# A change to a kernel

A Trainium2 kernel in raw Bass. Each change is traced through the code before it is run; then its result is given, and at the end why.

## The inputs

From the reference program:

~~~python
kernel_name = 'mk_conv_seq_d2_conv_nchw96_d1e003'
~~~

The reference program's inputs, by name, type and shape:

~~~text
x: float32 [16, 96, 64, 64]
L0_conv_fc1_w: float32 [96, 96]
L0_conv_fc1_b: float32 [96]
L0_conv_fc1_s: float32 [96]
L0_conv_fc1_t: float32 [96]
L0_conv_ew: float32 [192, 192]
L0_conv_eb: float32 [192]
L0_conv_es: float32 [192]
L0_conv_et: float32 [192]
L0_conv_fc2_w: float32 [96, 192]
L0_conv_fc2_b: float32 [96]
L0_conv_fc2_s: float32 [96]
L0_conv_fc2_t: float32 [96]
L1_conv_w1: float32 [576, 96]
L1_conv_g1: float32 [576]
L1_conv_b1: float32 [576]
L1_conv_m1: float32 [576]
L1_conv_v1: float32 [576]
L1_conv_wd: float32 [576, 1, 3, 3]
L1_conv_gd: float32 [576]
L1_conv_bd: float32 [576]
L1_conv_md: float32 [576]
L1_conv_vd: float32 [576]
L1_conv_w2: float32 [96, 576]
L1_conv_g2: float32 [96]
L1_conv_b2: float32 [96]
L1_conv_m2: float32 [96]
L1_conv_v2: float32 [96]
~~~

## The kernel

This version passes the check below. Parts that the changes do not touch are left out, as marked.

~~~python
import concourse.bass as bass
from concourse import mybir
from contextlib import ExitStack
B, C, H, W = 16, 96, 64, 64
WS = 8
NODES = WS * WS
O = 2 * C
KN = 8
HID = 576
FULL, HALF = HID // 128, HID % 128
PAIRS = (H // WS) * (W // WS) // 2
CHUNKS = H // WS
PPC = PAIRS // CHUNKS
CW = WS * W
STRIP = 16
STRIPS = H // STRIP
SLOTS = PAIRS // STRIPS
TAPS = 9
MISC = 3
PADW = W + 2
ONE128 = 128
NPAIRS, NSTRIPS = B * PAIRS, B * STRIPS
def valid(v, n):
    return not isinstance(v, int) or 0 <= v < n
FC1_AT = {5: (0, 7), 6: (1, 0), 13: (1, 1), 14: (1, 2), 21: (1, 3), 22: (1, 4), 29: (1, 5), 30: (1, 6)}
SSQ_AT = {2: (0, 5), 3: (0, 6), 6: (0, 7), 10: (1, 0), 18: (1, 1), 19: (1, 2), 22: (1, 3), 26: (1, 4)}
FC1_FIRST = {16: (1, 0), 17: (1, 1), 19: (1, 2), 20: (1, 3), 22: (1, 4), 29: (1, 5), 30: (1, 6)}
SSQ_FIRST = {17: (1, 0), 18: (1, 1), 20: (1, 2), 22: (1, 3), 26: (1, 4)}
NORMS_AT = 7
INV_AT = {8: 0}
ROWS_AT = 9
XN_AT = {11: 0, 12: 1, 13: 2, 14: 3}
W1_AT = {-1: [(0, 0), (0, 1)], 0: [(0, 2), (1, 0)], 1: [(1, 1), (1, 2)], 2: [(2, 0), (2, 1), (2, 2)],
         3: [(3, 0), (3, 1), (3, 2)], 4: [(4, 0), (4, 1)]}
TAP0_AT = {4: [2], 5: [4]}
TAP0_LATE = {0: [0], 1: [1], 4: [3]}
RELU2_AT = {6: [0], 7: [1], 10: [2], 11: [3, 4]}
W2_AT = {12: 0, 14: 1, 15: 2, 16: 3}
TAP_COUNTS = [5, 4, 5, 5, 5, 5, 6, 5]
ORDER = ('ssq', 'fc1', 'inv', 'fc2', 'w1', 'w2')
ADD_AT = {o + 1: q for o, q in W2_AT.items() if q % 2 == 1}
STORE_AT = {o + 2: q for o, q in W2_AT.items() if q % 2 == 1}
FIRST = [(g, k) for k in range(1, TAPS) for g in (0, 1)]
SECOND = [(g, k) for k in range(1, TAPS) for g in (2, 3, 4)]
TAP_AT = {2 + n: (FIRST + SECOND)[sum(TAP_COUNTS[:n]):sum(TAP_COUNTS[:n + 1])]
          for n in range(SLOTS)}
def w1_slot(gr, m):
    return next(o for o, parts in W1_AT.items() if (gr, m) in parts)
def due_in(table, b, p):
    found = []
    for o in sorted(table, reverse=True):
        if (p - o) % SLOTS == 0:
            k = (p - o) // SLOTS - 2
            if valid(STRIPS * b + k, NSTRIPS):
                found.append((o, k % STRIPS, STRIPS * b + k, table[o]))
    return found
def misc_jobs(b, p):
    jobs = []
# ... lines 59 to 62 left out
    first = isinstance(b, int) and b < 0
# ... lines 64 to 68 left out
    if q in INV_AT and valid(bi, B):
        jobs.append(("inv", bi, c0 + INV_AT[q]))
    if p % 4 == 1:
        bc, c = (b, (p - 5) // 4) if p >= 5 else (b - 1, CHUNKS - 1)
        if valid(bc, B):
            jobs.append(("fc2", bc, c))
    for _, t, s, fours in due_in(W2_AT, b, p):
        jobs.append(("w2", t, s, fours))
    for _, t, s, parts in due_in(W1_AT, b, p):
        jobs += [("w1", t, s, part) for part in parts]
    jobs.sort(key=lambda job: ORDER.index(job[0]))
    return jobs
PART_STARTS = (0.25, 0.5, 0.75)
def part_of(jobs, part):
    return [k for k in range(len(jobs)) if sum(k >= f * len(jobs) for f in PART_STARTS) == part]
def jobs_in(b, upto=PAIRS):
    return sum(len(misc_jobs(b, p)) for p in range(16 if b < 0 else 0, upto))
PER_IMAGE = jobs_in(1)
BEFORE = {-1: 0, 0: jobs_in(-1)}
# ... lines 88 to 91 left out
def jobs_before(b):
    return BEFORE[b] if isinstance(b, int) else BEFORE[1] + (b - 1) * PER_IMAGE
def job_at(b, p, kind, which):
    n = 0
    for pp in range(16 if isinstance(b, int) and b < 0 else 0, PAIRS):
        for j in misc_jobs(b, pp):
            n += 1
            if pp == p and j[0] == kind and j[-1] == which:
                return jobs_before(b) + n
    raise AssertionError((b, p, kind, which))
def bank_of(b, p, k):
    if not isinstance(b, int):
        b = 1
    return (jobs_in(b, p) + k) % MISC
def bank_free(b, p, k):
    if not isinstance(b, int):
        b = 1
    i = jobs_in(b, p) + k
    if i >= MISC:
        return MISC
    backs = []
    for n in [] if b < 0 else [jobs_in(0), jobs_in(1)] if b == 1 else [jobs_in(b - 1)]:
        backs += [i + n - j for j in range(n) if j % MISC == i % MISC][-1:]
    return min(backs, default=i + 1)
def when(b, p, ago):
    p -= ago
    return (b, p) if p >= 0 else (b - 1, p + PAIRS)
def tap_number(s, g, k):
    k -= 1
    return s * 5 * (TAPS - 1) + (2 * k + g if g < 2 else 2 * (TAPS - 1) + 3 * k + g - 2) + 1
def due(count):
    return not isinstance(count, int) or count > 0
def build(nc, x, p97, p128, rows97, consts, consts128, consts16, out):
    f32, f16, u32 = mybir.dt.float32, mybir.dt.float16, mybir.dt.uint32
    ALU, ACT, AX = mybir.AluOpType, mybir.ActivationFunctionType, mybir.AxisListType
    ctx = ExitStack()
    with ctx:
        def sb(name, shape, dt=f32):
            return ctx.enter_context(nc.sbuf_tensor(name, shape, dt))
        def pb(name, shape):
            return ctx.enter_context(nc.psum_tensor(name, shape, f32))
        def sem(name):
            return ctx.enter_context(nc.semaphore(name))
# ... lines 135 to 147 left out
        zrow = sb("zrow", [128, W])
        expo = sb("expo", [128, 1])
        def col97(k):
            return w97[0:C, k:k + 1]
        fc1T = w97[0:C, 0:C]
        w1T = w97[0:C, C:C + HID]
# ... lines 154 to 166 left out
        LK = c16[:, 256:256 + KN * 128].rearrange("p (k m) -> p k m", k=KN)
# ... lines 168 to 177 left out
        rows_dram = nc.dram_tensor("rows_dram", [2, 4 * CW], f32, kind="Internal").ap()
# ... lines 179 to 183 left out
        VU = sb("VU", [128, 2, 2, O])
        MV = sb("MV", [128, 2, 2, (KN + 1) * NODES])
# ... lines 186 to 190 left out
        x1 = sb("x1", [C, H, W])
        hpad = sb("hpad", [128, 5, STRIP + 2, PADW])
# ... lines 193 to 207 left out
        misc_ready, misc_evac = sem("misc_ready"), sem("misc_evac")
        ysq_ready, pool_step, inv_ready, rows_stored, rows_loaded, xn_ready = (sem(n) for n in (
            "ysq_ready", "pool_step", "inv_ready", "rows_stored", "rows_loaded", "xn_ready"))
        xs_ready = sem("xs_ready")
        score_ready, top8_ready, idx_ready, a_ready, feat_ready = (sem(n) for n in (
            "score_ready", "top8_ready", "idx_ready", "a_ready", "feat_ready"))
        featT_ready, featT_evac, onehot_in, onehot_ready = (sem(n) for n in (
            "featT_ready", "featT_evac", "onehot_in", "onehot_ready"))
        vu_ready, vu_evac, gather_ready, self_ready, gelu_done, self_gelu = (sem(n) for n in (
            "vu_ready", "vu_evac", "gather_ready", "self_ready", "gelu_done", "self_gelu"))
        sp_passed, pool_passed, dve_passed = sem("sp_passed"), sem("pool_passed"), sem("dve_passed")
        hid_ready, tap0_done, tap_done, relu_done = (sem(n) for n in (
            "hid_ready", "tap0_done", "tap_done", "relu_done"))
        block = ctx.enter_context(nc.Block())
        def image_loop(eng, image, tail):
            image(-1, 16, PAIRS)
            image(0, 0, PAIRS)
            with eng.Fori(1, B - 2, 2) as b:
                image(b, 0, PAIRS)
                image(b + 1, 0, PAIRS)
            image(B - 1, 0, PAIRS)
            image(B, 0, tail)
        @block.sync
        def _(sp):
            xv = x.rearrange("b c row col -> b c (row col)")
            ov = out.rearrange("b c row col -> b c (row col)")
            def load_half(b, h):
                sp.dma_start(xin[:, h, :], xv[b, :, h * 4 * CW:(h + 1) * 4 * CW]).then_inc(xin_load[h], 16)
            sp.dma_start(w97[:, :], p97).then_inc(w97_load, 16)
            load_half(0, 0)
            sp.dma_start(w128[:, :], p128).then_inc(param_load, 16)
            sp.dma_start(r97[:, :], rows97).then_inc(param_load, 16)
            sp.dma_start(cst[:, :], consts).then_inc(param_load, 16)
            sp.dma_start(eye128[:, :], consts128).then_inc(param_load, 16)
            sp.dma_start(c16f[:, :], consts16).then_inc(param_load, 16)
            load_half(0, 1)
            def broadcast_norms(b, p, bi, h):
                n = 2 * bi + h
                fb, fp = when(b, p, ROWS_AT - 8)
                sp.wait_ge(misc_evac, job_at(fb, fp, "inv", 4 * h))
                sp.sem_inc(sp_passed, 1)
                sp.dma_start(rows_dram.rearrange("k (r n) -> (k r) n", n=128), norm_rows[:, :]).then_inc(rows_stored, 16)
                sp.wait_ge(rows_stored, 16 * (n + 1))
                sp.sem_inc(sp_passed, 1)
                if due(count := 4 * n):
                    sp.wait_ge(xn_ready, count)
                sp.sem_inc(sp_passed, 1)
                rows = invb[:, :, :].rearrange("p c n -> p (c n)")
                sp.dma_start(rows[0:C, :], rows_dram[0:1, :].to_broadcast([C, 4 * CW])).then_inc(rows_loaded, 16)
                sp.dma_start(rows[C:C + 1, :], rows_dram[1:2, :]).then_inc(rows_loaded, 16)
            def image(b, p0, p1):
                for p in range(p0, p1):
                    h = 1 if p < 16 else 0
                    if p % 16 == ROWS_AT and valid(b if h else b + 1, B):
                        broadcast_norms(b, p, b if h else b + 1, h)
                    if p in (1, 8) and valid(b, B) and valid(b + 1, B):
                        h = p // 8
                        if due(count := CHUNKS * b + 4 * h + 4):
                            sp.wait_ge(ysq_ready, count)
                        sp.sem_inc(sp_passed, 1)
                        load_half(b + 1, h)
                    for o, t, s, q in due_in(STORE_AT, b, p):
                        sp.wait_ge(out_sum[q // 2], 16 * (s + 1))
                        sp.sem_inc(sp_passed, 1)
                        c = 2 * t + q // 2
                        bs = b if p - o >= 2 * SLOTS else b - 1
                        sp.dma_start(ov[bs, :, c * CW:(c + 1) * CW], res[:, q // 2, :]).then_inc(
                            store_done[q // 2], 16)
            image_loop(sp, image, TAIL)
            for k in range(2):
                sp.wait_ge(store_done[k], 16 * NSTRIPS)
        @block.gpsimd
        def _(pool):
            pool.wait_ge(consts_ready, 2)
            xv = x.rearrange("b c row col -> b c (row col)")
            x1v = x1[:, :, :].rearrange("c row col -> c (row col)")
            def add_input(b, p, bc, c):
                pool.wait_ge(misc_evac, job_at(b, p, "fc2", c))
                pool.sem_inc(pool_passed, 1)
                nc.gpsimd.dma_start(x1v[:, c * CW:(c + 1) * CW], xv[bc, :, c * CW:(c + 1) * CW],
                                    accum_op=ALU.add).then_inc(x1_sum[c % 4], 16)
            def add_x1(b, p, o, t, s, q):
                fb, fp = when(b, p, 1)
                pool.wait_ge(misc_evac, job_at(fb, fp, "w2", q))
                pool.sem_inc(pool_passed, 1)
                c = 2 * t + q // 2
                nc.gpsimd.dma_start(res[:, q // 2, :], x1v[:, c * CW:(c + 1) * CW],
                                    accum_op=ALU.add).then_inc(out_sum[q // 2], 16)
            def inverse_norms(b, p, bi, h):
                n = 2 * bi + h
                fb, fp = when(b, p, 1)
                if due(count := job_at(fb, fp, "ssq", 4 * h + 3)):
                    pool.wait_ge(misc_evac, count)
                if due(count := 32 * n):
                    pool.wait_ge(rows_loaded, count)
                pool.sem_inc(pool_passed, 1)
                inv = norms[:, 0, :]
                nc.gpsimd.tensor_scalar(clamped[:, :], ssq[:, :], 1e-24, None, ALU.max).then_inc(pool_step, 1)
                pool.wait_ge(pool_step, 4 * n + 1)
                nc.gpsimd.tensor_tensor(inv, clamped[:, :], expo[:, 0:1].to_broadcast([128, 4 * PPC]),
                                        ALU.pow).then_inc(pool_step, 1)
                pool.wait_ge(pool_step, 4 * n + 2)
                nc.gpsimd.tensor_tensor(sqn[:, 0, :], ssq[:, :], inv, ALU.mult).then_inc(pool_step, 1)
                pool.wait_ge(pool_step, 4 * n + 3)
                nc.gpsimd.tensor_tensor(sqn[:, 1, :], sqn[:, 0, :], inv, ALU.mult).then_inc(pool_step, 1)
                pool.wait_ge(pool_step, 4 * n + 4)
                pool.sem_inc(pool_passed, 1)
                nc.gpsimd.tensor_scalar(norms[:, 1, :], sqn[:, 1, :], -0.5, None, ALU.mult).then_inc(inv_ready, 1)
            def stationary_copy(bi, c):
                pool.wait_ge(xn_ready, CHUNKS * bi + c + 1)
                if due(count := PPC * (CHUNKS * bi + c - 3)):
                    pool.wait_ge(score_ready, count)
                pool.sem_inc(pool_passed, 1)
                nc.gpsimd.tensor_copy(xs[0:C, c % 4, :], xn[0:C, c % 4, :]).then_inc(xs_ready, 1)
            def image(b, p0, p1):
                for p in range(p0, p1):
                    h = 1 if p < 16 else 0
                    bi = b if h else b + 1
                    if p % 16 == NORMS_AT and valid(bi, B):
                        inverse_norms(b, p, bi, h)
                    for o, t, s, q in due_in(ADD_AT, b, p):
                        add_x1(b, p, o, t, s, q)
                    if p % 16 in XN_AT and valid(bi, B):
                        stationary_copy(bi, 4 * h + XN_AT[p % 16])
                    if p % 4 == 1:
                        bc, c = (b, (p - 5) // 4) if p >= 5 else (b - 1, CHUNKS - 1)
                        if valid(bc, B):
                            add_input(b, p, bc, c)
            image_loop(pool, image, TAIL)
        @block.tensor
        def _(pe):
            def shared_job(b, p, k, job):
                n = jobs_before(b) + jobs_in(b if isinstance(b, int) else 1, p) + k
                if due(count := n - bank_free(b, p, k) + 1):
                    pe.wait_ge(misc_evac, count)
                ps = pmisc[bank_of(b, p, k)]
                kind = job[0]
# ... lines 345 to 363 left out
                elif kind == "fc2":
# ... lines 365 to 369 left out
                    for w in range(2):
                        nc.tensor.matmul(pw[:, :, w, :], fc2T[:, 1 + w, :], hc[:, :, 2, :], start=(w == 0),
                                         stop=False)
                    last = nc.tensor.matmul(ps[0:C, :].rearrange("p (q n) -> p q n", q=PPC), fc2T[:, 0, :],
                                            hc[:, :, 0:2, :].rearrange("p q win n -> p q (win n)"), start=False,
                                            stop=True)
                elif kind == "w1":
                    t, s, (gr, m) = job[1:]
                    if gr == 0 and m == 0:
                        for c in range(2 * t + 1 if t else 0, min(2 * t + 2, CHUNKS - 1) + 1):
                            pe.wait_ge(x1_sum[c % 4], 8 * (s - t) + 16 * (c // 4 + 1))
                    top = STRIP * t - 1
                    if gr < FULL:
                        r0, r1 = 6 * m, 6 * m + 6
                        lo, hi = max(top + r0, 0), min(top + r1, H)
                        o = (lo - top - r0) * W
                        last = nc.tensor.matmul(ps[:, o:o + (hi - lo) * W], w1T[:, gr * 128:(gr + 1) * 128],
                                                x1[:, lo:hi, :], start=True, stop=True)
                    else:
                        for u in range(2):
                            first = top + 8 * u + 5 * m
                            lo, hi = max(first, 0), min(first + 5, H)
                            o = (lo - first) * W
                            last = nc.tensor.matmul(ps[64 * u:64 * u + 64, o:o + (hi - lo) * W],
                                                    w1T[:, FULL * 128:HID], x1[:, lo:hi, :], start=True, stop=True)
                else:
                    t, s, q = job[1:]
                    par = t % 2
                    if q == 0:
                        if due(count := 5 * (s + 1)):
                            pe.wait_ge(relu_done, count)
                    for gr in range(FULL):
                        nc.tensor.matmul(ps[0:C, 0:4 * W], w2T[:, gr, :], acc[:, par, gr, q * 4 * W:(q + 1) * 4 * W],
                                         start=(gr == 0), stop=False)
                    last = nc.tensor.matmul(ps[0:C, 0:4 * W], w2T[:, FULL + q // 2, :],
                                            acc[:, par, FULL, (q % 2) * 4 * W:(q % 2 + 1) * 4 * W],
                                            start=False, stop=True)
                last.then_inc(misc_ready, 1)
            def pair(p):
                p %= PAIRS
                return p // PPC, (p % PPC) * 128
            def scores(b, P, p):
# ... lines 412 to 417 left out
                S = pscore[:, 0:NODES]
# ... lines 419 to 421 left out
                for w in range(2):
                    last = nc.tensor.matmul(S[64 * w:64 * w + 64, :], Imask, negI, start=False, stop=True)
                last.then_inc(score_ready, 1)
            def feature_transpose(P, p):
                if due(count := P + 1):
                    pe.wait_ge(feat_ready, count)
                if due(count := P - 2):
                    pe.wait_ge(self_gelu, count)
                if due(count := P):
                    pe.wait_ge(featT_evac, count)
                nc.tensor.matmul(pself[:, 256:320], feat[:, p % 2, :], I2,
                                 start=True, stop=True).then_inc(featT_ready, 1)
            def expand(P, p):
                if due(count := P + 1):
                    pe.wait_ge(featT_evac, count)
                if due(count := P):
                    pe.wait_ge(vu_evac, count)
                for k in range(KN):
                    last = nc.tensor.matmul(pone[:, k, :], LK[:, k, :], featT[:, p % 2, :], start=True, stop=True)
                last.then_inc(onehot_in, 1)
            def values(P, p):
                c, o = pair(p)
                if due(count := P + 1):
                    pe.wait_ge(onehot_ready, count)
                for w in range(2):
                    nodes = y[:, c, o + NODES * w:o + NODES * (w + 1)]
                    for k in range(2):
                        h = 64 * (w ^ k)
                        last = nc.tensor.matmul(pvu[h:h + 64, O * w:O * (w + 1)], nodes, wVU[:, k, :], start=True,
                                                stop=True)
                last.then_inc(vu_ready, 1)
            def gather(P, p, part):
                n = 3 * P + part
                if due(count := n - 1):
# ... lines 456 to 461 left out
                else:
                    for w in range(2):
                        last = nc.tensor.matmul(ps[64 * w:64 * w + 64, :], VU[:, r, w, ONE128:O], cols[w],
                                                start=True, stop=True)
                last.then_inc(gather_ready, 1)
            def self_full(P, p):
                r = p % 2
                if due(count := P):
                    pe.wait_ge(self_gelu, count)
                pe.wait_ge(featT_evac, P + 3 if not isinstance(P, int) else min(P + 3, NPAIRS))
                for w in range(2):
                    nc.tensor.matmul(pself[:, 64 * w:64 * w + 64], VU[:, r, w, 0:ONE128], MV[:, r, w, KN * NODES:],
                                     start=True, stop=True)
            def self_half(P, p):
                r = p % 2
                for w in range(2):
                    last = nc.tensor.matmul(pself[64 * w:64 * w + 64, 128:192], VU[:, r, w, ONE128:O],
                                            MV[:, r, w, KN * NODES:], start=True, stop=True)
                last.then_inc(self_ready, 1)
            pe.wait_ge(consts_ready, 1)
            def image(b, p0, p1):
                for p in range(p0, p1):
                    P = PAIRS * b + p
# ... lines 485 to 517 left out
        def _(act):
            def shared_evac(b, p, k, job):
                n = jobs_before(b) + jobs_in(b if isinstance(b, int) else 1, p) + k
                ps = pmisc[bank_of(b, p, k)]
                kind = job[0]
                act.wait_ge(misc_ready, n + 1)
                if kind == "fc1":
                    bi, c = job[1:]
                    if due(count := PAIRS * (bi - 1) + PPC * (c + 1)):
                        act.wait_ge(vu_ready, count)
                    if due(count := CHUNKS * (bi - 1) + c + 1):
                        act.wait_ge(xn_ready, count)
                    src = ps[0:C, :].rearrange("p (row win col) -> p row win col", row=WS, win=WS)
                    dst = y[0:C, c, :].rearrange("p (win row col) -> p row win col", win=WS, row=WS)
                    nc.scalar.activation(dst, src, ACT.Identity, bias=l0sc[:, 0:1],
                                         scale=col97(V97 + 1)).then_inc(misc_evac, 1)
                    act.wait_ge(misc_evac, n + 1)
                    nc.scalar.activation(ysq[:, c % 2, :], y[0:C, c, :], ACT.Square).then_inc(ysq_ready, 1)
                elif kind == "ssq":
                    bi, c = job[1:]
                    if c % 4 == 0:
                        if due(count := 2 * bi + c // 4):
                            act.wait_ge(inv_ready, count)
                    nc.scalar.activation(ssq[:, (c % 4) * PPC:(c % 4 + 1) * PPC], ps[:, 0:PPC],
                                         ACT.Copy).then_inc(misc_evac, 1)
                elif kind == "inv":
                    bi, c = job[1:]
                    if due(count := 16 * (2 * bi + c // 4)):
                        act.wait_ge(rows_stored, count)
                    nc.scalar.activation(norm_rows[:, :], ps[0:8 * PPC, 0:128], ACT.Copy).then_inc(misc_evac, 1)
                elif kind == "fc2":
                    bc, c = job[1:]
                    src = ps[0:C, :].rearrange("p (win row col) -> p win row col", win=WS, row=WS)
                    dst = x1[:, c * WS:(c + 1) * WS, :].rearrange("p row (win col) -> p win row col", win=WS)
                    nc.scalar.activation(dst, src, ACT.Identity, bias=l0sc[:, 1:2]).then_inc(misc_evac, 1)
                elif kind == "w1":
                    t, s, (gr, m) = job[1:]
                    if m == 0:
                        if due(count := tap_number(s - 1, gr, TAPS - 1)):
                            act.wait_ge(tap_done, count)
                    sc, sh = sc1[:, gr:gr + 1], sh1[:, gr:gr + 1]
                    if gr < FULL:
                        r0, r1 = 6 * m, 6 * m + 6
                        if t == 0 and m == 0:
                            r0 = 1
                            nc.scalar.activation(hpad[:, gr, 0, 1:W + 1], zrow[:, :], ACT.Copy)
                        if t == STRIPS - 1 and m == 2:
                            r1 -= 1
                            nc.scalar.activation(hpad[:, gr, STRIP + 1, 1:W + 1], zrow[:, :], ACT.Copy)
                        o = (r0 - 6 * m) * W
                        nc.scalar.activation(hpad[:, gr, r0:r1, 1:W + 1],
                                             ps[:, o:o + (r1 - r0) * W].rearrange("p (row col) -> p row col", col=W),
                                             ACT.Relu, bias=sh, scale=sc).then_inc(misc_evac, 1)
                    else:
                        edge = 0 if (t == 0 and m == 0) else 1 if (t == STRIPS - 1 and m == 1) else None
                        if edge is None:
                            nc.scalar.activation(hpad[:, gr, 5 * m:5 * m + 5, 1:W + 1],
                                                 ps[:, 0:5 * W].rearrange("p (row col) -> p row col", col=W),
                                                 ACT.Relu, bias=sh, scale=sc).then_inc(misc_evac, 1)
                        else:
                            zr = 9 * edge
                            h = 64 * edge
                            nc.scalar.activation(hpad[h:h + 64, gr, zr, 1:W + 1], zrow[h:h + 64, :], ACT.Copy)
                            for u in range(2):
                                r0, r1 = 5 * m, 5 * m + 5
                                if u == edge:
                                    r0, r1 = (1, 5) if edge == 0 else (5, 9)
                                o = (r0 - 5 * m) * W
                                h = 64 * u
                                last = nc.scalar.activation(
                                    hpad[h:h + 64, gr, r0:r1, 1:W + 1],
                                    ps[h:h + 64, o:o + (r1 - r0) * W].rearrange("p (row col) -> p row col", col=W),
                                    ACT.Relu, bias=sh[h:h + 64, :], scale=sc[h:h + 64, :])
                            last.then_inc(misc_evac, 1)
                else:
                    t, s, q = job[1:]
                    cc = q // 2
                    if q % 2 == 0:
                        if due(count := 16 * s):
                            act.wait_ge(store_done[cc], count)
                    nc.scalar.activation(res[:, cc, (q % 2) * 4 * W:(q % 2 + 1) * 4 * W], ps[0:C, 0:4 * W],
                                         ACT.Identity, bias=sc2[:, 1:2]).then_inc(misc_evac, 1)
            def featT_copy(P, p):
                act.wait_ge(featT_ready, P + 1)
                if due(count := P - 1):
                    act.wait_ge(onehot_in, count)
                nc.scalar.activation(featT[:, p % 2, :], pself[:, 256:320], ACT.Copy).then_inc(featT_evac, 1)
            def feature_square(P, p):
                act.wait_ge(a_ready, P + 1)
                nc.scalar.activation(feat[:, p % 2, 2 * KN:4 * KN], feat[:, p % 2, 0:2 * KN], ACT.Square).then_inc(feat_ready, 1)
            def onehot(P, p):
                act.wait_ge(onehot_in, P + 1)
                if due(count := P - 1):
                    act.wait_ge(self_ready, count)
                for w in range(2):
                    h = 64 * w
                    last = nc.scalar.activation(MV[h:h + 64, p % 2, w, 0:KN * NODES].rearrange("p (n k) -> p n k", k=KN),
                                                pone[h:h + 64, :, :].rearrange("p k n -> p n k"), ACT.Relu,
                                                bias=nbias[h:h + 64, :], scale=1.0)
                last.then_inc(onehot_ready, 1)
            def vu_copy(P, p):
                act.wait_ge(vu_ready, P + 1)
                r = p % 2
                nc.scalar.activation(VU[:, r, :, :], pvu[:, 0:2 * O].rearrange("p (win o) -> p win o", win=2),
                                     ACT.Copy).then_inc(vu_evac, 1)
            def gelu(P, p, part):
                act.wait_ge(gather_ready, 3 * P + part + 1)
                if part == 0:
                    if due(count := P - 1):
                        act.wait_ge(hid_ready, count)
                nc.scalar.activation(g[:, p % 2, part, :, 0:KN],
                                     pg[(3 * p + part) % 2][:, :].rearrange("p (n k) -> p n k", k=KN),
                                     ACT.Gelu).then_inc(gelu_done, 1)
            def gelu_self(P, p):
                act.wait_ge(self_ready, P + 1)
                nc.scalar.activation(g[:, p % 2, :, :, KN],
                                     pself[:, 0:192].rearrange("p (c n) -> p c n", c=3),
                                     ACT.Gelu).then_inc(self_gelu, 1)
            def tap0(b, p, o, t, gr):
                m = 2 if gr < FULL else 1
                fb, fp = when(b, p, o - w1_slot(gr, m))
                act.wait_ge(misc_evac, job_at(fb, fp, "w1", (gr, m)))
                rows = STRIP if gr < FULL else STRIP // 2
                nc.scalar.activation(acc[:, t % 2, gr, 0:rows * W].rearrange("p (row col) -> p row col", col=W),
                                     hpad[:, gr, 0:rows, 0:W], ACT.Copy, scale=wd[:, gr, 0:1]).then_inc(tap0_done, 1)
            def relu2(s, par, gr):
                if due(count := tap_number(s, gr, TAPS - 1)):
                    act.wait_ge(tap_done, count)
                n = STRIP * W if gr < FULL else STRIP * W // 2
                nc.scalar.activation(acc[:, par, gr, 0:n], acc[:, par, gr, 0:n], ACT.Relu,
                                     bias=shd[:, gr:gr + 1], scale=scd[:, gr:gr + 1]).then_inc(relu_done, 1)
            act.wait_ge(bn_sqrt_in, 4)
            nc.scalar.activation(v2_row, v2_row, ACT.Sqrt).then_inc(bn_sqrt_out, 1)
            nc.scalar.activation(bn[:, 0:2, :], bn[:, 0:2, :], ACT.Sqrt).then_inc(bn_sqrt_out, 1)
            nc.scalar.activation(tmp2[:, 0:1], tmp2[:, 0:1], ACT.Sqrt).then_inc(bn_sqrt_out, 1)
            act.wait_ge(consts_ready, 1)
            def image(b, p0, p1):
                for p in range(p0, p1):
                    P = PAIRS * b + p
                    if isinstance(b, int) and b == -1 and p == 16 + NORMS_AT:
                        act.wait_ge(consts_ready, 2)
                    jobs = misc_jobs(b, p)
                    h = 1 if p < 16 else 0
                    bi = b if h else b + 1
                    if valid(P, NPAIRS):
                        gelu(P, p, 0)
                    if valid(P + 2, NPAIRS):
                        featT_copy(P + 2, p + 2)
                    for k in part_of(jobs, 0):
                        shared_evac(b, p, k, jobs[k])
                    for o, t, s, groups in due_in(TAP0_AT, b, p):
                        for gr in groups:
                            tap0(b, p, o, t, gr)
                    if valid(P + 1, NPAIRS):
                        onehot(P + 1, p + 1)
                    if valid(P, NPAIRS):
                        gelu(P, p, 1)
                    for k in part_of(jobs, 1):
                        shared_evac(b, p, k, jobs[k])
                    for k in part_of(jobs, 2) + part_of(jobs, 3):
                        shared_evac(b, p, k, jobs[k])
                    if valid(P + 1, NPAIRS):
                        vu_copy(P + 1, p + 1)
                    if valid(P + 3, NPAIRS):
                        feature_square(P + 3, p + 3)
                    if valid(P, NPAIRS):
                        gelu(P, p, 2)
                        gelu_self(P, p)
                    for o, t, s, groups in due_in(TAP0_LATE, b, p):
                        for gr in groups:
                            tap0(b, p, o, t, gr)
                    for _, t, s, groups in due_in(RELU2_AT, b, p):
                        for gr in groups:
                            relu2(s, t % 2, gr)
            image_loop(act, image, TAIL)
        @block.vector
        def _(dve):
            steps = [0]
            def step(ins):
                steps[0] += 1
                ins.then_inc(dve_setup, 1)
                dve.wait_ge(dve_setup, steps[0])
# ... lines 700 to 713 left out
            EPS = 1e-5
            nc.vector.tensor_scalar(bn[:, 0, :], bnp[:, 3, :], EPS, None, ALU.add).then_inc(bn_sqrt_in, 1)
            nc.vector.tensor_scalar(bn[:, 1, :], bnp[:, 7, :], EPS, None, ALU.add).then_inc(bn_sqrt_in, 1)
            nc.vector.tensor_scalar(tmp2[:, 0:1], col97(V97 + 9), EPS, None, ALU.add).then_inc(bn_sqrt_in, 1)
            nc.vector.tensor_scalar(v2_row, v2_row, EPS, None, ALU.add).then_inc(bn_sqrt_in, 1)
            step(nc.vector.tensor_copy(c16[:, :], c16f[:, :]))
            for r in range(2):
# ... lines 721 to 746 left out
            def largest(P, p):
                if due(count := P + 1):
                    dve.wait_ge(score_ready, count)
                dve.sem_inc(dve_passed, 1)
                nc.vector.max(top8[:, p % 2, :], pscore[:, 0:NODES]).then_inc(top8_ready, 1)
            def indices(P, p):
                r = p % 2
                if due(count := P + 1):
                    dve.wait_ge(top8_ready, count)
                dve.sem_inc(dve_passed, 1)
                nc.vector.max_index(idx[:, r, :], top8[:, r, :], pscore[:, 0:NODES]).then_inc(idx_ready, 1)
            def feature_a(P, p):
                r = p % 2
                if due(count := P + 1):
                    dve.wait_ge(idx_ready, count)
                if due(count := P - 1):
                    dve.wait_ge(featT_ready, count)
                nc.vector.scalar_tensor_tensor(out=feat[:, r, 0:2 * KN].rearrange("p (win k) -> p win k", win=2),
                                               in0=idx[:, r, :].unsqueeze(1).to_broadcast([128, 2, KN]),
                                               scalar=-32.0, in1=maskw, op0=ALU.add, op1=ALU.mult).then_inc(a_ready, 1)
            def normalise(b, p, bi, c):
                dve.wait_ge(rows_loaded, 32 * (2 * bi + c // 4 + 1))
                if due(count := PPC * (CHUNKS * bi + c - 3)):
                    dve.wait_ge(score_ready, count)
                if due(count := CHUNKS * bi + c - 3):
                    dve.wait_ge(xs_ready, count)
                nc.vector.tensor_tensor(xn[:, c % 4, :], y[:, c, :], invb[:, c % 4, :], ALU.mult).then_inc(xn_ready, 1)
            def maxima(P, p):
                c, j, r = (p % PAIRS) // PPC, p % PPC, p % 2
                if due(count := P + 1):
                    dve.wait_ge(self_gelu, count)
                nc.vector.tensor_reduce(hid[:, c % 2, j, :, :], g[:, r], op=ALU.max, axis=AX.X).then_inc(hid_ready, 1)
            def tap(s, sp_, gr, k):
                dy, dx = k // 3, k % 3
                n = STRIP if gr < FULL else STRIP // 2
                src = hpad[:, gr, dy:dy + n, dx:dx + W]
                dst = acc[:, sp_, gr, 0:n * W].rearrange("p (row col) -> p row col", col=W)
                wk = wd[:, gr, k:k + 1]
                if k == 1:
                    dve.wait_ge(tap0_done, 5 * s + gr + 1)
                else:
                    dve.wait_ge(tap_done, tap_number(s, gr, k - 1))
                nc.vector.scalar_tensor_tensor(out=dst, in0=src, scalar=wk, in1=dst, op0=ALU.mult,
                                               op1=ALU.add).then_inc(tap_done, 1)
            def image(b, p0, p1):
                for p in range(p0, p1):
                    P = PAIRS * b + p
# ... lines 794 to 816 left out
TAIL = SLOTS + max(STORE_AT) + 1
P97 = C + HID + 12
P128 = 12 * C + 45 + 40
CF = 81 + NODES
C16 = 256 + KN * 128
def kernel(**inputs):
# ... lines 823 to 826 left out
    def l0(n):
        return f["L0_conv_" + n]
    def l1(n):
        return f["L1_conv_" + n]
    def grouped(v):
        v = v.reshape(HID, -1)
        full = v[:FULL * 128].reshape(FULL, 128, -1).transpose(1, 0, 2)
        half = np.concatenate([v[FULL * 128:]] * 2, 0)[:, None, :]
        return np.concatenate([full, half], 1)
# ... lines 836 to 880 left out
    args = [nc.dram_tensor(f"in_{n}_dram", a.shape, mybir.dt.from_np(a.dtype), kind="ExternalInput").ap()
            for n, a in arrays.items()]
    out = nc.dram_tensor("out_0_dram", f["x"].shape, mybir.dt.float32, kind="ExternalOutput").ap()
# ... lines 884 to 887 left out
~~~

## The check

Each version is built for the chip and then run in the instruction-level simulator with its race detector on. The run must end, and the outputs must be finite and agree with the reference within bounds. A version can fail by a data race, a semaphore race, a deadlock, NaN or inf, wrong values, a read of memory that it has not written, or a refusal by the build. The simulator fills memory that was never written with NaN and refuses most reads of bytes that still belong to an earlier tile.

## Change 1, to the kernel above

~~~diff
--- before.py
+++ after.py
@@ -30,8 +30,10 @@
 INV_AT = {8: 0}
 ROWS_AT = 9
 XN_AT = {11: 0, 12: 1, 13: 2, 14: 3}
-W1_AT = {-1: [(0, 0), (0, 1)], 0: [(0, 2), (1, 0)], 1: [(1, 1), (1, 2)], 2: [(2, 0), (2, 1), (2, 2)],
-         3: [(3, 0), (3, 1), (3, 2)], 4: [(4, 0), (4, 1)]}
+W1_AT = {-1: [(0, 0), (0, 1), (0, 2)], 0: [(1, 0)], 1: [(1, 1), (1, 2)], 2: [(2, 0), (2, 1), (2, 2)],
+         3: [(3, 0), (3, 1), (3, 2), (4, 0), (4, 2)]}
+KEEP_AT = {-2: (0, 1), 2: (2, 3)}
+UPPER_AT, LOWER_AT = {2: FULL}, {4: FULL}
 TAP0_AT = {4: [2], 5: [4]}
 TAP0_LATE = {0: [0], 1: [1], 4: [3]}
 RELU2_AT = {6: [0], 7: [1], 10: [2], 11: [3, 4]}
@@ -46,6 +48,8 @@
           for n in range(SLOTS)}
 def w1_slot(gr, m):
     return next(o for o, parts in W1_AT.items() if (gr, m) in parts)
+def w1_last(t, gr):
+    return (gr, 2 if t == 0 else 1 if gr < FULL else 0)
 def due_in(table, b, p):
     found = []
     for o in sorted(table, reverse=True):
@@ -75,7 +79,7 @@
     for _, t, s, fours in due_in(W2_AT, b, p):
         jobs.append(("w2", t, s, fours))
     for _, t, s, parts in due_in(W1_AT, b, p):
-        jobs += [("w1", t, s, part) for part in parts]
+        jobs += [("w1", t, s, part) for part in parts if part[1] < 2 or t == 0]
     jobs.sort(key=lambda job: ORDER.index(job[0]))
     return jobs
 PART_STARTS = (0.25, 0.5, 0.75)
@@ -215,6 +219,7 @@
             "featT_ready", "featT_evac", "onehot_in", "onehot_ready"))
         vu_ready, vu_evac, gather_ready, self_ready, gelu_done, self_gelu = (sem(n) for n in (
             "vu_ready", "vu_evac", "gather_ready", "self_ready", "gelu_done", "self_gelu"))
+        kept, kept_half = sem("kept"), sem("kept_half")
         sp_passed, pool_passed, dve_passed = sem("sp_passed"), sem("pool_passed"), sem("dve_passed")
         hid_ready, tap0_done, tap_done, relu_done = (sem(n) for n in (
             "hid_ready", "tap0_done", "tap_done", "relu_done"))
@@ -266,6 +271,19 @@
                             sp.wait_ge(ysq_ready, count)
                         sp.sem_inc(sp_passed, 1)
                         load_half(b + 1, h)
+                    for o, t, s, gr in due_in(UPPER_AT, b, p):
+                        if due(count := tap_number(s - 1, gr, TAPS - 1)):
+                            sp.wait_ge(tap_done, count)
+                        sp.sem_inc(sp_passed, 1)
+                        if t == 0:
+                            sp.dma_start(hpad[0:64, gr, 0, 1:W + 1], zrow[0:64, :]).then_inc(kept_half, 16)
+                        else:
+                            sp.dma_start(hpad[0:64, gr, 0:2, :], hpad[64:128, gr, 8:10, :]).then_inc(kept_half, 16)
+                    for o, t, s, gr in due_in(LOWER_AT, b, p):
+                        fb, fp = when(b, p, o - w1_slot(gr, 0))
+                        sp.wait_ge(misc_evac, job_at(fb, fp, "w1", (gr, 0)))
+                        sp.sem_inc(sp_passed, 1)
+                        sp.dma_start(hpad[64:128, gr, 0:2, :], hpad[0:64, gr, 8:10, :]).then_inc(kept_half, 16)
                     for o, t, s, q in due_in(STORE_AT, b, p):
                         sp.wait_ge(out_sum[q // 2], 16 * (s + 1))
                         sp.sem_inc(sp_passed, 1)
@@ -286,6 +304,14 @@
                 pool.sem_inc(pool_passed, 1)
                 nc.gpsimd.dma_start(x1v[:, c * CW:(c + 1) * CW], xv[bc, :, c * CW:(c + 1) * CW],
                                     accum_op=ALU.add).then_inc(x1_sum[c % 4], 16)
+            def keep(t, s, gr):
+                if due(count := tap_number(s - 1, gr, TAPS - 1)):
+                    pool.wait_ge(tap_done, count)
+                pool.sem_inc(pool_passed, 1)
+                if t == 0:
+                    nc.gpsimd.tensor_copy(hpad[:, gr, 0, 1:W + 1], zrow[:, :]).then_inc(kept, 1)
+                else:
+                    nc.gpsimd.tensor_copy(hpad[:, gr, 0:2, :], hpad[:, gr, STRIP:STRIP + 2, :]).then_inc(kept, 1)
             def add_x1(b, p, o, t, s, q):
                 fb, fp = when(b, p, 1)
                 pool.wait_ge(misc_evac, job_at(fb, fp, "w2", q))
@@ -325,6 +351,9 @@
                     bi = b if h else b + 1
                     if p % 16 == NORMS_AT and valid(bi, B):
                         inverse_norms(b, p, bi, h)
+                    for o, t, s, groups in due_in(KEEP_AT, b, p):
+                        for gr in groups:
+                            keep(t, s, gr)
                     for o, t, s, q in due_in(ADD_AT, b, p):
                         add_x1(b, p, o, t, s, q)
                     if p % 16 in XN_AT and valid(bi, B):
@@ -378,19 +407,19 @@
                     if gr == 0 and m == 0:
                         for c in range(2 * t + 1 if t else 0, min(2 * t + 2, CHUNKS - 1) + 1):
                             pe.wait_ge(x1_sum[c % 4], 8 * (s - t) + 16 * (c // 4 + 1))
-                    top = STRIP * t - 1
-                    if gr < FULL:
-                        r0, r1 = 6 * m, 6 * m + 6
-                        lo, hi = max(top + r0, 0), min(top + r1, H)
-                        o = (lo - top - r0) * W
-                        last = nc.tensor.matmul(ps[:, o:o + (hi - lo) * W], w1T[:, gr * 128:(gr + 1) * 128],
+                    top = STRIP * t + 1
+                    if m == 2:
+                        n = 128 if gr < FULL else HALF
+                        last = nc.tensor.matmul(ps[0:n, 0:W], w1T[:, gr * 128:gr * 128 + n], x1[:, 0, :], start=True,
+                                                stop=True)
+                    elif gr < FULL:
+                        lo, hi = top + 8 * m, min(top + 8 * m + 8, H)
+                        last = nc.tensor.matmul(ps[:, 0:(hi - lo) * W], w1T[:, gr * 128:(gr + 1) * 128],
                                                 x1[:, lo:hi, :], start=True, stop=True)
                     else:
                         for u in range(2):
-                            first = top + 8 * u + 5 * m
-                            lo, hi = max(first, 0), min(first + 5, H)
-                            o = (lo - first) * W
-                            last = nc.tensor.matmul(ps[64 * u:64 * u + 64, o:o + (hi - lo) * W],
+                            lo, hi = top + 8 * u, min(top + 8 * u + 8, H)
+                            last = nc.tensor.matmul(ps[64 * u:64 * u + 64, 0:(hi - lo) * W],
                                                     w1T[:, FULL * 128:HID], x1[:, lo:hi, :], start=True, stop=True)
                 else:
                     t, s, q = job[1:]
@@ -556,39 +585,31 @@
                         if due(count := tap_number(s - 1, gr, TAPS - 1)):
                             act.wait_ge(tap_done, count)
                     sc, sh = sc1[:, gr:gr + 1], sh1[:, gr:gr + 1]
-                    if gr < FULL:
-                        r0, r1 = 6 * m, 6 * m + 6
-                        if t == 0 and m == 0:
-                            r0 = 1
-                            nc.scalar.activation(hpad[:, gr, 0, 1:W + 1], zrow[:, :], ACT.Copy)
-                        if t == STRIPS - 1 and m == 2:
-                            r1 -= 1
+                    if m == 2:
+                        h = 128 if gr < FULL else HALF
+                        nc.scalar.activation(hpad[0:h, gr, 1, 1:W + 1], ps[0:h, 0:W], ACT.Relu, bias=sh[0:h, :],
+                                             scale=sc[0:h, :]).then_inc(misc_evac, 1)
+                    elif gr < FULL or t < STRIPS - 1:
+                        if gr == FULL:
+                            act.wait_ge(kept_half, 32 * s + 16)
+                        elif m == 1:
+                            act.wait_ge(kept, FULL * s + gr + 1)
+                        r0 = 2 + 8 * m
+                        r1 = r0 + 8 - (m == 1 and t == STRIPS - 1)
+                        if m == 1 and t == STRIPS - 1:
                             nc.scalar.activation(hpad[:, gr, STRIP + 1, 1:W + 1], zrow[:, :], ACT.Copy)
-                        o = (r0 - 6 * m) * W
                         nc.scalar.activation(hpad[:, gr, r0:r1, 1:W + 1],
-                                             ps[:, o:o + (r1 - r0) * W].rearrange("p (row col) -> p row col", col=W),
+                                             ps[:, 0:(r1 - r0) * W].rearrange("p (row col) -> p row col", col=W),
                                              ACT.Relu, bias=sh, scale=sc).then_inc(misc_evac, 1)
                     else:
-                        edge = 0 if (t == 0 and m == 0) else 1 if (t == STRIPS - 1 and m == 1) else None
-                        if edge is None:
-                            nc.scalar.activation(hpad[:, gr, 5 * m:5 * m + 5, 1:W + 1],
-                                                 ps[:, 0:5 * W].rearrange("p (row col) -> p row col", col=W),
-                                                 ACT.Relu, bias=sh, scale=sc).then_inc(misc_evac, 1)
-                        else:
-                            zr = 9 * edge
-                            h = 64 * edge
-                            nc.scalar.activation(hpad[h:h + 64, gr, zr, 1:W + 1], zrow[h:h + 64, :], ACT.Copy)
-                            for u in range(2):
-                                r0, r1 = 5 * m, 5 * m + 5
-                                if u == edge:
-                                    r0, r1 = (1, 5) if edge == 0 else (5, 9)
-                                o = (r0 - 5 * m) * W
-                                h = 64 * u
-                                last = nc.scalar.activation(
-                                    hpad[h:h + 64, gr, r0:r1, 1:W + 1],
-                                    ps[h:h + 64, o:o + (r1 - r0) * W].rearrange("p (row col) -> p row col", col=W),
-                                    ACT.Relu, bias=sh[h:h + 64, :], scale=sc[h:h + 64, :])
-                            last.then_inc(misc_evac, 1)
+                        act.wait_ge(kept_half, 32 * s + 16)
+                        nc.scalar.activation(hpad[64:128, gr, 9, 1:W + 1], zrow[64:128, :], ACT.Copy)
+                        for h, n in ((0, 8), (64, 7)):
+                            last = nc.scalar.activation(
+                                hpad[h:h + 64, gr, 2:2 + n, 1:W + 1],
+                                ps[h:h + 64, 0:n * W].rearrange("p (row col) -> p row col", col=W),
+                                ACT.Relu, bias=sh[h:h + 64, :], scale=sc[h:h + 64, :])
+                        last.then_inc(misc_evac, 1)
                 else:
                     t, s, q = job[1:]
                     cc = q // 2
@@ -633,10 +654,13 @@
                 nc.scalar.activation(g[:, p % 2, :, :, KN],
                                      pself[:, 0:192].rearrange("p (c n) -> p c n", c=3),
                                      ACT.Gelu).then_inc(self_gelu, 1)
-            def tap0(b, p, o, t, gr):
-                m = 2 if gr < FULL else 1
-                fb, fp = when(b, p, o - w1_slot(gr, m))
-                act.wait_ge(misc_evac, job_at(fb, fp, "w1", (gr, m)))
+            def tap0(b, p, o, t, s, gr):
+                if gr < FULL:
+                    act.wait_ge(kept, FULL * s + gr + 1)
+                else:
+                    act.wait_ge(kept_half, 32 * s + 32)
+                fb, fp = when(b, p, o - w1_slot(*w1_last(t, gr)))
+                act.wait_ge(misc_evac, job_at(fb, fp, "w1", w1_last(t, gr)))
                 rows = STRIP if gr < FULL else STRIP // 2
                 nc.scalar.activation(acc[:, t % 2, gr, 0:rows * W].rearrange("p (row col) -> p row col", col=W),
                                      hpad[:, gr, 0:rows, 0:W], ACT.Copy, scale=wd[:, gr, 0:1]).then_inc(tap0_done, 1)
@@ -667,7 +691,7 @@
                         shared_evac(b, p, k, jobs[k])
                     for o, t, s, groups in due_in(TAP0_AT, b, p):
                         for gr in groups:
-                            tap0(b, p, o, t, gr)
+                            tap0(b, p, o, t, s, gr)
                     if valid(P + 1, NPAIRS):
                         onehot(P + 1, p + 1)
                     if valid(P, NPAIRS):
@@ -685,7 +709,7 @@
                         gelu_self(P, p)
                     for o, t, s, groups in due_in(TAP0_LATE, b, p):
                         for gr in groups:
-                            tap0(b, p, o, t, gr)
+                            tap0(b, p, o, t, s, gr)
                     for _, t, s, groups in due_in(RELU2_AT, b, p):
                         for gr in groups:
                             relu2(s, t % 2, gr)
~~~

### Trace

1. Hunks in order.
 - `W1_AT` is regrouped: key -1 has `(0,0),(0,1),(0,2)`, key 0 has `(1,0)`, key 3 gains `(4,0),(4,2)`, and `(4,1)` goes.
 - New tables: `KEEP_AT`, `UPPER_AT`, `LOWER_AT`. New helper: `w1_last`.
 - `misc_jobs` emits `m == 2` parts only for `t == 0`.
 - Two semaphores are added: `kept`, `kept_half`.
 - sp: an UPPER and a LOWER DMA into `hpad[.., 4, 0:2]`.
 - Pool: `keep` writes `hpad[:, gr, 0:2]` for gr 0..3.
 - PE: w1 matmuls start at `top = STRIP*t + 1`, eight rows each, plus a one-row `m == 2` job into `pmisc`.
 - ACT: evacuation writes `hpad` rows 2..9, 10..17, or row 1.
 - `tap0` gains `s` and waits on `kept`/`kept_half`.

2. Geometry. `hpad` row r holds x1 row 16t-1+r. For gr < 4, m=0 covers x1 rows 16t+1..16t+8 into `r0 = 2`, and m=1 covers the next eight into row 10; both match. Rows 0,1 (x1 16t-1, 16t) are the previous strip's rows 16,17, which `keep` copies. For t=0, row 0 is zero and row 1 is x1 row 0 from `x1[:, 0, :]`. For t=3, m=1: lo=57, hi=64, seven rows into 10..16, and row 17 gets zrow. The values agree.

3. Group 4. The lower half has x1 row 16t-1+r and the upper half 16t+7+r. Rows 2..9 receive 16t+1+8u onward, as `top + 8 * u` gives. Lower rows 0,1 equal the previous upper rows 8,9 (`hpad[64:128, gr, 8:10, :]`). Upper rows 0,1 equal the lower rows 8,9 of the same strip. At t=3 the upper half gets seven rows and zrow at row 9. Full-width copies carry the border columns, which the taps read before too; their setup lines are left out.

4. Shapes and legality. 8*64 = 512 fp32 fills one bank, the limit per matmul. `ps[0:64, 0:W]` with `w1T[:, 512:576]` is a 64-column stationary. `hpad` and `zrow` are both f32 (the default of `sb`), so the sp DMAs cast nothing, as HWDGE requires in the Trainium skill's DMA page. Pool's copy touches only SBUF, which GpSimd may access.

5. Is `kept` counted in order? `due_in` puts key -2 of strip s at p=14+8s and key 2 at p=18+8s, followed by key -2 of s+1 at p=22+8s. Increments run gr 0,1,2,3 per strip, so `FULL * s + gr + 1` is exactly the copy for gr: s=0 gives 1..4, s=1 gives 5..8, s=63 ends at 256. Pool alone increments it.

6. Does `keep` race with ACT or the taps? It waits `tap_number(s-1, gr, 8)`, the last tap of that group. That tap follows tap0, which followed `misc_evac` of the evacuation that wrote rows 16,17, so the read is ordered. Its write of rows 0,1 follows every old reader. ACT m=0 writes rows 2..9 meanwhile, disjoint. ACT m=1 overwrites 16,17 only after `act.wait_ge(kept, ...)`. At t=0 the `m == 2` row 1 is disjoint from row 0 and comes after that wait.

7. Can two DMAs on `kept_half` fill each other's count? The skill's DMA page warns that two in flight on one semaphore can. UPPER s takes the count to 32s+16. LOWER s waits `misc_evac` of `(4,0)`, which ACT produced after `act.wait_ge(kept_half, 32 * s + 16)`; so UPPER has landed. UPPER s+1 waits `tap_number(s, 4, 8)` = 40(s+1), behind tap0 of s, which waited 32s+32; so LOWER has landed. Never two in flight, and each wait has one possible increment.

8. Bytes of those DMAs. UPPER reads upper rows 8,9 before ACT rewrites them: both branches for gr 4 hold the 32s+16 wait. LOWER writes upper rows 0,1 after sp passed UPPER's `tap_done` wait. LOWER reads lower rows 8,9 after their evacuation, and tap0's 32s+32 wait stands before the next overwrite. At s=0 UPPER has no tap wait and reads zrow: sp has already waited, in `broadcast_norms` at image -1, p=25, for an inv evacuation that ACT makes after `consts_ready` 2. The zrow write itself is in left-out setup; ACT already read it behind that semaphore.

9. `tap0` and its job. At t=0 `w1_last` is `(gr, 2)`, after `(gr, 0)` and `(gr, 1)` in order; otherwise `(gr, 1)`, or `(4, 0)`. Slots: gr 0 at -1, gr 1 at 1, gr 2 at 2, gr 3 and 4 at 3; tap0 runs at 0, 1 (late), 4, 4, 5. At p=0, gr 0 goes back by one to (b-1, 31), key -1, t=2, part `(0,1)`, which exists. LOWER at key 4 looks back one pair to `(4,0)`, also present. The five w1 keys have residues 7,0,1,2,3, so `job_at` finds a unique part.

10. Job counts and banks. w1 jobs per image drop from 56 to 14+3*9 = 41; the steady residue modulo 3 is unchanged, as 15 fewer is a multiple of 3. `job_at`, `bank_of` and `bank_free` recompute from `misc_jobs`, which PE and ACT share. Image starts take the minimum distance in `bank_free`, hence a stricter wait. Lines 88 to 91 and the PE interleaving are left out. At p=19 at most six jobs split 2,1,2,1 over parts, against three banks.

11. Deadlock? Taps of groups 0,1 end at key 5 (cumulative 19 ≥ 16), which is -3 of the next strip; keep is at -2. Groups 2..4 end at key 9, which is 1 of the next; keep and UPPER are at 2, gr 4's evacuation at 3, LOWER at 4, tap0 at 5. Pool's earlier `add_input` (p%4 == 1) and sp's stores await work of the same or earlier pairs. Each wait points backward in pair order, so no cycle appears.

12. x1 reads. PE still waits `x1_sum` at gr 0, m 0 for chunks up to 2t+2, containing row 16t+16; at t=0 it waits chunks 0..2, containing row 0. Moving `(4, *)` one slot earlier only makes PE's w1 reads of x1 end earlier, before the next fc2.

13. Weighing: no fault survives. The riskiest new access is the cross-partition pair of DMAs on `kept_half`, closed by ACT's `kept_half >= 32*s+16` before the `(4,0)` evacuation and tap0's `32*s+32`. Residual risk lies in the left-out PE interleaving and setup. The forecast is a pass.

Verdict before the run: it passes the check (chance of passing: 88 in 100).

### Result

The version passed the check. It also gave the right result on a Trainium2 chip.

## Why change 1 passed

A near version failed with a data race:

~~~text
RaceCondition: Serialization hazard (Pool instruction with Q7 core 4 reading SBUF partitions 64-79 then Pool instruction with Q7 core 0 reading SBUF partitions 64-79): the earlier instruction is Pool instruction #44 and engine Pool is only synchronized with Pool instructions through #41 when the current instruction issues; two Q7 cores both reading, or both writing, the same 16 SBUF partitions at the same time can corrupt data and hang the Pool engine (seen on trn2 hardware). Make the Pool engine wait for the earlier instruction's completion before it issues the current one.
Earlier instruction:
[cut]
~~~

From that version to this one (the hunks that bear on the fault; 5 others are left out):

~~~diff
--- before.py
+++ after.py
@@ -32,8 +32,7 @@
 XN_AT = {11: 0, 12: 1, 13: 2, 14: 3}
 W1_AT = {-1: [(0, 0), (0, 1), (0, 2)], 0: [(1, 0)], 1: [(1, 1), (1, 2)], 2: [(2, 0), (2, 1), (2, 2)],
-         3: [(3, 0), (3, 1), (3, 2)], 4: [(4, 0), (4, 2)]}
-KEEP_AT = {-2: (0, 1), 2: (2, 3, 4)}
-OTHER_AT = 5
-KEPT = 6
+         3: [(3, 0), (3, 1), (3, 2), (4, 0), (4, 2)]}
+KEEP_AT = {-2: (0, 1), 2: (2, 3)}
+UPPER_AT, LOWER_AT = {2: FULL}, {4: FULL}
 TAP0_AT = {4: [2], 5: [4]}
 TAP0_LATE = {0: [0], 1: [1], 4: [3]}
@@ -273,4 +272,17 @@
                         sp.sem_inc(sp_passed, 1)
                         load_half(b + 1, h)
+                    for o, t, s, gr in due_in(UPPER_AT, b, p):
+                        if due(count := tap_number(s - 1, gr, TAPS - 1)):
+                            sp.wait_ge(tap_done, count)
+                        sp.sem_inc(sp_passed, 1)
+                        if t == 0:
+                            sp.dma_start(hpad[0:64, gr, 0, 1:W + 1], zrow[0:64, :]).then_inc(kept_half, 16)
+                        else:
+                            sp.dma_start(hpad[0:64, gr, 0:2, :], hpad[64:128, gr, 8:10, :]).then_inc(kept_half, 16)
+                    for o, t, s, gr in due_in(LOWER_AT, b, p):
+                        fb, fp = when(b, p, o - w1_slot(gr, 0))
+                        sp.wait_ge(misc_evac, job_at(fb, fp, "w1", (gr, 0)))
+                        sp.sem_inc(sp_passed, 1)
+                        sp.dma_start(hpad[64:128, gr, 0:2, :], hpad[0:64, gr, 8:10, :]).then_inc(kept_half, 16)
                     for o, t, s, q in due_in(STORE_AT, b, p):
                         sp.wait_ge(out_sum[q // 2], 16 * (s + 1))
@@ -297,16 +309,8 @@
                     pool.wait_ge(tap_done, count)
                 pool.sem_inc(pool_passed, 1)
-                h = 128 if gr < FULL else 64
                 if t == 0:
-                    nc.gpsimd.tensor_copy(hpad[0:h, gr, 0, 1:W + 1], zrow[0:h, :]).then_inc(kept, 1)
-                elif gr < FULL:
+                    nc.gpsimd.tensor_copy(hpad[:, gr, 0, 1:W + 1], zrow[:, :]).then_inc(kept, 1)
+                else:
                     nc.gpsimd.tensor_copy(hpad[:, gr, 0:2, :], hpad[:, gr, STRIP:STRIP + 2, :]).then_inc(kept, 1)
-                else:
-                    nc.gpsimd.tensor_copy(hpad[0:64, gr, 0:2, :], hpad[64:128, gr, 8:10, :]).then_inc(kept, 1)
-            def keep_other_half(b, p, s):
-                fb, fp = when(b, p, OTHER_AT - w1_slot(FULL, 0))
-                pool.wait_ge(misc_evac, job_at(fb, fp, "w1", (FULL, 0)))
-                pool.sem_inc(pool_passed, 1)
-                nc.gpsimd.tensor_copy(hpad[64:128, FULL, 0:2, :], hpad[0:64, FULL, 8:10, :]).then_inc(kept, 1)
             def add_x1(b, p, o, t, s, q):
                 fb, fp = when(b, p, 1)
~~~

The easiest break was moving group 4's overlap rows between partition halves. The near version did this on Pool with `nc.gpsimd.tensor_copy(hpad[0:64, gr, 0:2, :], hpad[64:128, gr, 8:10, :])`. A Pool instruction counts its cores from the operand's start partition, so core 0 reads partitions 64-79 there. A full-width copy starting at 0, such as `hpad[:, gr, STRIP:STRIP + 2, :]`, gives 64-79 to core 4.

That is the message's pair of readers. Likely they are `keep` for group 3 and then group 4, since `(2, 3, 4)` issues them back to back. The only waits between them are on `tap_done`, and the message has Pool synchronized only through #41 when #44 is the earlier instruction. The message supplies the rule that two cores both reading the same 16 partitions need a completion wait. The Trainium skill's GPSIMD page adds that consecutive Pool instructions are no barrier between cores.

This version's `KEEP_AT = {-2: (0, 1), 2: (2, 3)}` leaves Pool only copies whose input and output start at partition 0. The printed Pool work in `inverse_norms` and `stationary_copy` also starts at 0. The half swaps become `sp.dma_start(...)` on `kept_half`, with no Pool core involved; `act.wait_ge(kept_half, 32 * s + 16)` and `32 * s + 32` order their bytes and their count.

The trace in hindsight. The forecast was right. Steps 7 and 8 decided it: the `kept_half` ordering recounts correctly (UPPER 32s+16, LOWER 32s+32, last tap 40(s+1)). The trace did not ask which Q7 cores serve which partitions. Step 6 closed the Pool copies against ACT and the taps only, so the danger the near run exposed, which this version avoids, stayed unexamined.

Two steps are false. Step 9: "after `(gr, 0)` and `(gr, 1)` in order" does not hold for group 4, whose only parts are `(4, 0)` and `(4, 2)`. Step 11: "Each wait points backward in pair order" is too strong, since `W1_AT` evacuates `(2, 1)` at key 2 and `KEEP_AT` makes group 2's copy at the same key, so ACT waits on `kept` within one pair; no cycle follows, because that copy waits on taps that end a pair earlier.

Steps 3, 8, 10 and 11 leaned partly on left-out setup, job selection or PE interleaving. The pass settles, in the simulator's run, the doubts about deadlock and banks; the chip run gave the right result.

To carry over. When a copy that shifts data between partition halves is put on Pool, compare each operand's start partition with those of the neighbouring Pool instructions, and look for a wait on the earlier one's completion where different cores reach the same 16 partitions. If the copy goes to a DMA instead, recheck its semaphore counts and the waits that order its bytes.
